# A change to a kernel

A Trainium2 kernel in raw Bass. Each change is traced through the code before it is run; then its result is given, and at the end why.

## The inputs

From the reference program:

~~~python
kernel_name = 'mk_gnn_preln_d4_gnn_r8_20fe96'
~~~

The reference program's inputs, by name, type and shape:

~~~text
x: float32 [6250, 128]
src: int32 [106250]
dst: int32 [106250]
L0_gnn_mlp_w1: float32 [256, 64]
L0_gnn_mlp_b1: float32 [64]
L0_gnn_mlp_w2: float32 [64, 1]
L0_gnn_mlp_b2: float32 [1]
L0_gnn_conv_w: float32 [128, 128]
L0_gnn_conv_b: float32 [128]
L1_gnn_W1: float32 [128, 256]
L1_gnn_b1: float32 [256]
L1_gnn_W2: float32 [256, 128]
L1_gnn_b2: float32 [128]
L2_gnn_Wm1: float32 [128, 256]
L2_gnn_bm1: float32 [256]
L2_gnn_Wm2: float32 [256, 128]
L2_gnn_bm2: float32 [128]
L2_gnn_Wn1: float32 [256, 256]
L2_gnn_bn1: float32 [256]
L2_gnn_Wn2: float32 [256, 128]
L2_gnn_bn2: float32 [128]
L3_gnn_W0: float32 [128, 128]
L3_gnn_b0: float32 [128]
L3_gnn_W1: float32 [128, 128]
L3_gnn_b1: float32 [128]
L3_gnn_W2: float32 [128, 128]
L3_gnn_b2: float32 [128]
~~~

## The kernel

This version passes the check below. Parts that the changes do not touch are left out, as marked.

~~~python
import concourse.bass as bass
from concourse import mybir
from contextlib import ExitStack
P = 128
N = 6250
E = 106250
D = 128
MH = 64
HID = 256
EPS = 1e-5
WIN_SHIFT = 7
NW = -(-N // P)
CB = 5
NC = -(-NW // CB)
NB = NC * CB
CN = CB * P
T = -(-E // P)
TC = -(-T // P)
TPAD = TC * P
STEPS = T + NW - 1
S = 4
RING = 6
# ... lines 23 to 25 left out
KEYS = 4
NORMS = 4
GROUPS = -(-STEPS // S)
# ... lines 29 to 34 stand in the diff
EARLIER = len(SETS) - 1
# ... lines 36 to 38 left out
RUN = 1024
RUN_TILES = RUN // P
RUNS = -(-E // RUN)
SLOTS = RUNS - 1
RA = RUNS // S
COLS = RUNS * RUN_TILES
# ... lines 45 to 56 left out
def after(eng, sem, value):
    if value > 0:
        eng.wait_ge(sem, value)
def pipeline(count, stages):
    for at in range(count + max(lag for lag, _ in stages)):
        for lag, stage in stages:
            if 0 <= at - lag < count:
                stage(at - lag)
class Own:
    def __init__(self, eng, sem):
        self.eng, self.sem, self.n = eng, sem, 0
    def done(self, instruction):
        instruction.then_inc(self.sem, 1)
        self.n += 1
    def wait(self):
        self.eng.wait_ge(self.sem, self.n)
def build(nc, a, out):
# ... lines 74 to 80 stand in the diff
    key_list = nc.dram_tensor("key_list", (KPAD, P), f32, kind="Internal").ap()
    adj = nc.dram_tensor("adj", (BLOCKS * P << ROW_BITS, 1), f16, kind="Internal").ap()
    adj_rows = adj.rearrange("(w p r) o -> w p (r o)", p=P, r=1 << ROW_BITS)
    with ExitStack() as ctx, ExitStack() as early:
        def sb(name, shape, dt=f32, at=ctx):
            return at.enter_context(nc.sbuf_tensor(name, shape, dt))
        def sem(name):
            return ctx.enter_context(nc.semaphore(name))
        x = sb("x", [P, NB, D])
        acc = sb("acc", [P, NB, D])
# ... lines 91 to 97 left out
        ident = sb("ident", [P, P])
# ... lines 99 to 102 left out
        room = spare_sum[:, :, :].rearrange("p c j -> p (c j)").bitcast(f32)
# ... lines 104 to 111 stand in the diff
        w_up2 = sb("w_L2_gnn_Wn1", [P, 2, HID])
        w_down = {n: sb("w_" + n, [P, 2, D]) for n in ("L1_gnn_W2", "L2_gnn_Wm2", "L2_gnn_Wn2")}
        b_row = {n: sb("b_" + n, [P, D]) for n in ("L0_gnn_conv_b", "L1_gnn_b2", "L2_gnn_bm2", "L2_gnn_bn2",
                                                   "L3_gnn_b0", "L3_gnn_b1", "L3_gnn_b2")}
        b_col = {n: sb("b_" + n, [P, 2]) for n in ("L1_gnn_b1", "L2_gnn_bm1", "L2_gnn_bn1")}
        b_mlp1 = sb("b_mlp1", [P, MH])
        w_mlp2 = sb("w_mlp2", [P, MH])
        b_mlp2 = sb("b_mlp2", [P, 1])
        half_b2 = sb("half_b2", [P, 1])
        src_of = sb("src_of", [P, KPAD], i32, early)
        local_dst = sb("local_dst", [P, KPAD], f32, early)
        window_of = sb("window_of", [P, KPAD], i32, early)
        weight = sb("weight", [P, KPAD], f32, early)
        tile_of = sb("tile_of", [P, TC], i32, early)
        h = sb("h", [P, NB, D], f32, early)
        dst_mlp = sb("dst_mlp", [P, NB, PARTS, MH], bf16, early)
        key = sb("key", [P, KPAD], f32, early)
        key_row = sb("key_row", [P, KEYS, S, P], f32, early)
        chunk_of = sb("chunk_of", [P, KPAD], f32, early)
# ... lines 131 to 145 left out
        ones = sb("ones", [P, P], f32, early)
# ... lines 147 to 153 left out
        rest = sb("rest", [P, 2, S], f32, early)
        weight_parts = sb("weight_parts", [P, 2, S, PARTS + 1], bf16, early)
        logit = sb("logit", [P, 2, S], f32, early)
        tanh_half = sb("tanh_half", [P, 2, S], f32, early)
# ... lines 158 to 176 stand in the diff
            onehot = sb("onehot", [P, SUMS, S, P], f32, turned)
# ... lines 178 to 201 left out
        stats_d = sb("stats_d", [P, nc.vector.BN_STATS_DIM])
# ... lines 203 to 212 stand in the diff
        ps_onehot_t = ps[:, 0:2 * BANK].bitcast(bf16).rearrange("p (r n) -> p r n", r=2)[:, :, 0:S * P].rearrange(
            "p r (s e) -> p r s e", s=S)
        ps_mlp = ps[:, 4 * BANK:6 * BANK].rearrange("p (r s m) -> p r s m", r=2, m=MH)
# ... lines 216 to 232 stand in the diff
        ps_down = ps[:, 5 * BANK:5 * BANK + D]
        def signals(name):
            return dict(
                fed=sem(name + "_fed"),
                turned=sem(name + "_turned"),
                turned_sb=sem(name + "_turned_sb"),
                multiplied=sem(name + "_multiplied"),
                taken=sem(name + "_taken"),
                written=sem(name + "_written"),
                stored=sem(name + "_stored"),
                variances=sem(name + "_variances"),
                roots=sem(name + "_roots"),
# ... lines 245 to 251 stand in the diff
        UPDATE = dict(kind="update", up=w_up2, up_b=b_col["L2_gnn_bn1"], down=w_down["L2_gnn_Wn2"])
# ... lines 253 to 255 left out
        LAYER = [GCN1, MESSAGE, UPDATE, GCN3A, GCN3B, GCN3C]
# ... lines 257 to 259 left out
        iotas = sem("iotas")
        prep = sem("prep")
        reached_set = sem("reached_set")
        tiles_counted = sem("tiles_counted")
        tile_of_set = sem("tile_of_set")
        steps_in = sem("steps_in")
        rows_f_set = sem("rows_f_set")
# ... lines 267 to 274 stand in the diff
        passed = sem("passed")
        inverses = sem("inverses")
        degree_roots = sem("degree_roots")
        in_sets_set = sem("in_sets_set")
        combined = sem("combined")
        spared = sem("spared")
        needed_counted = sem("needed_counted")
        needed_set = sem("needed_set")
        rows_n_set = sem("rows_n_set")
# ... lines 284 to 335 left out
        d_root = sem("d_root")
# ... lines 337 to 344 stand in the diff
            return range(SCATTERS * g // GROUPS, SCATTERS * (g + 1) // GROUPS)
# ... lines 346 to 366 left out
        def _(sp):
# ... lines 368 to 374 stand in the diff
            sp.wait_ge(pads_set, 2)
            for e, name in enumerate(("src", "dst")):
                sp.dma_start(rows_i[0:rest_rows, e, TC - 1, :],
# ... lines 378 to 397 stand in the diff
            sp.wait_ge(zero_set, 1)
            for g in range(GROUPS):
                rows_gathered(sp, g)
                sp.dma_start(h_rows[g].rearrange("p (s d) -> p s d", s=S), rows_0[:, g % RING, :, MH:MH + D]).then_inc(rows_kept[g % RING], 16)
# ... lines 402 to 439 left out
            for b in range(DB - 5, DB):
# ... lines 441 to 447 stand in the diff
        @block.gpsimd
        def _(pool):
            nc.gpsimd.iota(step_iota[:, :], [[1, KPAD]], base=0, channel_multiplier=0,
                           allow_small_or_imprecise_dtypes=True).then_inc(iotas, 1)
            nc.gpsimd.iota(tile_iota[:, :], [[P, TC]], base=0, channel_multiplier=1,
                           allow_small_or_imprecise_dtypes=True).then_inc(iotas, 1)
# ... lines 454 to 469 left out
            nc.gpsimd.affine_select(out=shift[:, :], in_=shift[:, :], compare_op=ALU.not_equal, fill=-1.0, base=1,
                                    pattern=[[-1, P]], channel_multiplier=1).then_inc(iotas, 1)
            nc.gpsimd.iota(dump[:, :], [[1, S]], base=DUMP * P, channel_multiplier=1 << ROW_BITS).then_inc(iotas, 1)
            nc.gpsimd.iota(dump_f[:, :], [[1, S]], base=DUMP * P, channel_multiplier=1 << ROW_BITS,
                           allow_small_or_imprecise_dtypes=True).then_inc(iotas, 1)
            nc.gpsimd.iota(spare_row[:, :, :], [[1, SLOTS], [0, RUN_TILES]], base=SPARE * P, channel_multiplier=0,
# ... lines 476 to 487 stand in the diff
                after(pool, rows_kept[g % RING], 16 * (g // RING))
                for s in range(S):
                    k = g * S + s
                    nc.gpsimd.indirect_dma_start(out=rows_0[:, g % RING, s, :], out_offset=None, in_=table[:, :],
                                                 in_offset=bass.IndirectOffsetOnAxis(ap=src_of[:, k:k + 1], axis=0)).then_inc(gathered[g % RING], 16)
            def scatter(g):
                pool.wait_ge(deduped, g + 1)
                for s in range(S):
                    k = g * S + s
# ... lines 497 to 503 stand in the diff
            for g in range(SCATTERS):
# ... lines 505 to 535 stand in the diff
                nc.scalar.copy(onehot_t[:, g % 2], ps_onehot_t[:, g % 2]).then_inc(e_turned_sb, 1)
# ... lines 537 to 540 left out
            def tanh_group(g):
                act.wait_ge(e_logit, g + 1)
                after(act, e_weight, g - 1)
# ... lines 544 to 550 stand in the diff
            nc.scalar.activation(dinv[:, :, :], dinv[:, :, :], ACT.Sqrt).then_inc(degree_roots, 1)
# ... lines 552 to 601 left out
                    take_root()
# ... lines 603 to 622 stand in the diff
            last.then_inc(nat_turned, 1)
# ... lines 624 to 645 stand in the diff
                    after(pe, p["turned_sb"], i)
                    for b in range(CB):
                        last = nc.tensor.transpose(ps_t[:, b * P:(b + 1) * P], chunk[:, b, :], ident[:, :])
                    last.then_inc(p["turned"], 1)
                def multiply(i):
                    after(pe, p["turned_sb"], i + 1)
                    after(pe, p["taken"], i)
                    for b in range(CB):
                        last = nc.tensor.matmul(ps_out[:, b, :], chunk_t[:, b * P:(b + 1) * P], p["conv"][:, :],
                                                start=True, stop=True)
                    last.then_inc(p["multiplied"], 1)
                pipeline(NC, [(0, turn), (1, multiply)])
# ... lines 658 to 690 left out
            def sum_rows(g):
                pe.wait_ge(onehots, GROUPS + g + 1)
                after(pe, added, (g - SUMS + 1) * S)
                pe.wait_ge(rows_back[g % RING], 16 * (g // RING + 1))
                for s in range(S):
                    last = nc.tensor.matmul(products[:, g % SUMS, s, :], onehot[:, g % SUMS, s, :], rows[:, g % RING, s, :],
# ... lines 697 to 705 stand in the diff
            pipeline(GROUPS, [(4, sum_degrees), (1, dst_half), (0, turn_onehots)])
# ... lines 707 to 769 left out
                    last = nc.tensor.matmul(ps_down, source_t[:, 0, :], one["conv"][:, :], start=True, stop=True)
# ... lines 771 to 797 left out
        def _(dve):
            made = [0]
            def link(instruction):
                made[0] += 1
                instruction.then_inc(prep, 1)
                dve.wait_ge(prep, made[0])
# ... lines 804 to 818 stand in the diff
                last = nc.vector.tensor_scalar(reached[:, c, :], step_iota[:, :], last_step[:, c:c + 1], None, ALU.is_gt)
            last.then_inc(reached_set, 1)
            for n in range(EARLIER):
# ... lines 822 to 837 stand in the diff
            dve.wait_ge(nat_changes, 1)
            nc.vector.tensor_scalar(changed[:, :].rearrange("p (h k) -> p h k", h=2), ps_changes, 0.0, None,
                                    ALU.not_equal).then_inc(changed_set, 1)
            of_runs = dst_nat[:, RUN_TILES:COLS].rearrange("p (n t) -> p n t", t=RUN_TILES)
# ... lines 842 to 851 stand in the diff
            nc.vector.tensor_copy(src_i[:, :], src_nat[:, :])
# ... lines 853 to 867 left out
            for k in range(2):
                at = COLS - 1 - (1 - k) * S
# ... lines 870 to 872 left out
            link(nc.vector.scalar_tensor_tensor(src_nat[:, :].rearrange("p (h k) -> p h k", h=2), ps_runs, float(1 << ROW_BITS),
                                                src_nat[:, :].rearrange("p (h k) -> p h k", h=2), ALU.mult, ALU.add))
# ... lines 875 to 893 stand in the diff
                return dinv[:, n, bass.ds(i * CB, CB)].unsqueeze(2).to_broadcast([P, CB, D])
            def row(b, m=D):
                return b[:, :].unsqueeze(1).to_broadcast([P, CB, m])
            def normalize(p, i, own, into):
                dve.sem_inc(passed, 1)
                for b in range(CB):
                    last = nc.vector.bn_stats(stats[:, b, :], x[:, bass.ds(i * CB + b, 1), :].rearrange("p o d -> p (o d)"))
                own.done(last)
                own.wait()
                dve.sem_inc(passed, 1)
                for b in range(CB):
                    last = nc.vector.bn_aggr(moments[:, b, :], stats[:, b, :])
                own.done(last)
                own.wait()
                nc.vector.tensor_scalar(rstd[:, :], moments[:, :, 1], EPS, None, ALU.add).then_inc(p["variances"], 1)
                after(dve, p["roots"], i + 1)
                own.done(nc.vector.reciprocal(rstd[:, :], rstd[:, :]))
                own.wait()
                for b in range(CB):
                    last = nc.vector.tensor_scalar(into[:, b, :], x[:, bass.ds(i * CB + b, 1), :].rearrange("p o d -> p (o d)"),
                                                   moments[:, b, 0:1], rstd[:, b:b + 1], ALU.subtract, ALU.mult)
                own.done(last)
                own.wait()
            def chunks(p, pre_item, post_item):
                own_pre, own_post = Own(dve, p["own_pre"]), Own(dve, p["own_post"])
                def pre_stage(i):
                    pre_item(i, own_pre)
                def post_stage(i):
                    after(dve, p["multiplied"], i + 1)
                    post_item(i, own_post)
                pipeline(NC, [(0, pre_stage), (1, post_stage)])
# ... lines 925 to 949 stand in the diff
# ... lines 950 to 983 left out
            def write_weights(g):
# ... lines 985 to 992 left out
                nc.vector.tensor_tensor(left, now, split[:, :, 0], ALU.subtract).then_inc(splitting, 1)
                dve.wait_ge(splitting, g * 4 + 3)
# ... lines 995 to 1001 stand in the diff
            for part in range(1, PARTS):
                nc.vector.tensor_tensor(deg[:, :, 0], deg[:, :, 0], deg[:, :, part], ALU.add).then_inc(inverses, 1)
                dve.wait_ge(inverses, part)
            both = deg[:, :, 0:PARTS + 1:PARTS].rearrange("p b c -> p c b")
            nc.vector.tensor_scalar(deg_ok[:, :, :], both, 1.0, 0.0, ALU.add, ALU.is_gt)
            nc.vector.tensor_scalar(dinv[:, :, :], both, 1.0, 1e-30, ALU.add, ALU.max).then_inc(inverses, 1)
# ... lines 1008 to 1055 left out
                nc.vector.tensor_tensor(chunk[:, :, :], some(acc, i), inverse(0, i), ALU.mult).then_inc(CONV0["fed"], 1)
# ... lines 1057 to 1071 left out
                nc.vector.tensor_tensor(to[2], table_f[:, :, :], to[1], ALU.subtract).then_inc(CONV0["written"], 1)
# ... lines 1073 to 1186 left out
~~~

## The check

Each version is built for the chip and then run in the instruction-level simulator with its race detector on. The run must end, and the outputs must be finite and agree with the reference within bounds. A version can fail by a data race, a semaphore race, a deadlock, NaN or inf, wrong values, a read of memory that it has not written, or a refusal by the build. The simulator fills memory that was never written with NaN and refuses most reads of bytes that still belong to an earlier tile.

## Change 1, to the kernel above

~~~diff
--- before.py
+++ after.py
@@ -29,6 +29,10 @@
 KPAD = TPAD
 FAR = 1 << 20
 PARTS = 3
+MB = 4
+MC = -(-NW // MB)
+STAT = ((0, 24), (24, NW))
+X_PIECES = ((0, 12), (12, 24), (24, 36), (36, N // P))
 assert KPAD >= GROUPS * S and 1 << WIN_SHIFT == P
 DB = -(-N // P)
 SETS = ((0, 28), (28, 38), (38, 44), (44, 47), (47, DB))
@@ -74,7 +78,7 @@
     f32, i32, bf16, f16 = mybir.dt.float32, mybir.dt.int32, mybir.dt.bfloat16, mybir.dt.float16
     ALU, ACT, AX = mybir.AluOpType, mybir.ActivationFunctionType, mybir.AxisListType
     ENG = mybir.EngineType
-    table = nc.dram_tensor("table", (NB * P, MH + D), f32, kind="Internal").ap()
+    table = nc.dram_tensor("table", (NW * P, MH + D), f32, kind="Internal").ap()
     h_rows = nc.dram_tensor("h_rows", (GROUPS, P, S * D), f32, kind="Internal").ap()
     low_list = nc.dram_tensor("low_list", (KPAD, P), bf16, kind="Internal").ap()
     edge_list = [nc.dram_tensor(n, (TPAD, P), i32, kind="Internal").ap() for n in ("src_list", "dst_list")]
@@ -104,8 +108,23 @@
         chunk = room[:, 0:CN].rearrange("p (b d) -> p b d", b=CB)
         chunk_t = room[:, CN:2 * CN]
         table_f = room[:, 2 * CN:3 * CN].rearrange("p (b d) -> p b d", b=CB)
-        dst_rest, src_mlp = (room[:, 2 * CN + k * CB * MH:2 * CN + (k + 1) * CB * MH].rearrange("p (b m) -> p b m", b=CB)
-                             for k in range(2))
+        node_pre = room[:, 0:2 * MB * D].rearrange("p (r b d) -> p r b d", r=2, b=MB)
+        node_t = room[:, 2 * MB * D:4 * MB * D].rearrange("p (r n) -> p r n", r=2)
+        at = 4 * MB * D
+        dst_rest = room[:, at:at + MB * MH].rearrange("p (b m) -> p b m", b=MB)
+        at += MB * MH
+        node_stats = room[:, at:at + NW * nc.vector.BN_STATS_DIM].rearrange("p (b c) -> p b c", b=NW)
+        at += NW * nc.vector.BN_STATS_DIM
+        node_moments = room[:, at:at + NW * nc.vector.BN_AGGR_DIM].rearrange("p (b c) -> p b c", b=NW)
+        at += NW * nc.vector.BN_AGGR_DIM
+        node_rstd = room[:, at:at + NW]
+        at += NW
+        shift = room[:, at:at + P]
+        at += P
+        upto = room[:, at:at + P // 2].bitcast(bf16)
+        at += P // 2
+        ones_b = room[:, at:at + P // 2].bitcast(bf16)
+        assert at + P // 2 <= DB * P // 2
         w_mlp_cat = sb("w_mlp_cat", [P, 2 * MH])
         w_conv = {n: sb("w_" + n, [P, D]) for n in ("L0_gnn_conv_w", "L3_gnn_W0", "L3_gnn_W1", "L3_gnn_W2")}
         w_up = {n: sb("w_" + n, [P, HID]) for n in ("L1_gnn_W1", "L2_gnn_Wm1")}
@@ -158,19 +177,14 @@
         with ExitStack() as first:
             step_iota = sb("step_iota", [P, KPAD], f32, first)
             window_f = sb("window_f", [P, KPAD], f32, first)
-            shift = sb("shift", [P, P], f32, first)
-            upto = sb("upto", [P, P], bf16, first)
-            rows_n = sb("rows_n", [P, 2, TC, P], f32, first)
+            under_rows = sb("under_rows", [P, RING * S * (MH + D) - 2 * KPAD], f32, first)
+            carried = sb("carried", [P, SLOTS * RUN_TILES], f32, first)
+            spare_row = sb("spare_row", [P, SLOTS, RUN_TILES], f32, first)
+            place_n = sb("place_n", [P, KPAD], i32, first)
+            changed = sb("changed", [P, KPAD], bf16, first)
+            late = sb("late", [P, SLOTS], f32, first)
             src_nat = sb("src_nat", [P, KPAD], f32, first)
-            dst_nat = sb("dst_nat", [P, KPAD], f32, first)
-            changed = sb("changed", [P, KPAD], bf16, first)
-            carried = sb("carried", [P, SLOTS * RUN_TILES], f32, first)
-            late = sb("late", [P, EARLIER, SLOTS], f32, first)
-            spare_row = sb("spare_row", [P, SLOTS, RUN_TILES], f32, first)
-        place_n = step_iota.ap().bitcast(i32)
-        src_i, dst_i = (rows_n[:, e, :, :].rearrange("p c j -> p (c j)").bitcast(i32) for e in range(2))
-        low_i = src_i.rearrange("p (c j) -> p c j", c=TC)
-        low_b = rows_n[:, 1, :, :].rearrange("p c j -> p (c j)").bitcast(bf16)[:, 0:TC * P].rearrange("p (c j) -> p c j", c=TC)
+        dst_nat = weight
         key_rows = src_nat[:, :].rearrange("p (c j) -> p c j", c=TC)
         with ExitStack() as turned:
             rows = sb("rows", [P, RING, S, D], f32, turned)
@@ -203,10 +217,18 @@
         moments_d = sb("moments_d", [P, nc.vector.BN_AGGR_DIM])
         rstd_d = sb("rstd_d", [P, 1])
         zero16 = slot_of[:, :, :].rearrange("p w j -> p (w j)").bitcast(f16)
-        rows_i = h.ap().rearrange("p b d -> p (b d)").bitcast(i32)[:, 0:2 * TC * P].rearrange(
-            "p (e c j) -> p e c j", e=2, c=TC)
-        reached = acc.ap().rearrange("p b d -> p (b d)")[:, 0:TC * KPAD].rearrange("p (c k) -> p c k", c=TC)
-        rows_f = acc.ap().rearrange("p b d -> p (b d)")[:, 0:2 * TC * P].rearrange("p (e c j) -> p e c j", e=2, c=TC)
+        rows_i = key_row.ap().rearrange("p r s e -> p (r s e)").bitcast(i32)[:, 0:2 * TC * P].rearrange("p (e c j) -> p e c j", e=2, c=TC)
+        spot = acc.ap().rearrange("p b d -> p (b d)")
+        REACHED = TC * KPAD // 2
+        reached = spot[:, 0:REACHED].bitcast(bf16).rearrange("p (c k) -> p c k", c=TC)
+        rows_f = spot[:, 0:2 * TC * P].rearrange("p (e c j) -> p e c j", e=2, c=TC)
+        rows_s = rows_f.bitcast(i32)
+        low_i = spot[:, 2 * TC * P:3 * TC * P].bitcast(i32).rearrange("p (c j) -> p c j", c=TC)
+        low_b = spot[:, 3 * TC * P:3 * TC * P + TC * P // 2].bitcast(bf16).rearrange("p (c j) -> p c j", c=TC)
+        rows_n = rows_f
+        src_i, dst_i = (rows_n[:, e, :, :].rearrange("p c j -> p (c j)").bitcast(i32) for e in range(2))
+        src_mlp = spot[:, REACHED:REACHED + NW * MH].rearrange("p (b m) -> p b m", b=NW)
+        assert 3 * TC * P + TC * P // 2 <= REACHED and REACHED + NW * MH <= NB * D
         ps = ctx.enter_context(nc.psum_tensor("ps", [P, 4096], f32))
         BANK = 512
         products = ps[:, 0:SUMS * BANK].rearrange("p (r s d) -> p r s d", r=SUMS, s=S)
@@ -216,17 +238,19 @@
         ps_deg = ps[:, 6 * BANK:6 * BANK + NW * (PARTS + 1)]
         ps_inv = ps[:, 4 * BANK:8 * BANK].rearrange("p (r h n) -> p r h n", r=2, h=2)[:, :, :, 0:S // 2 * PARTS * DB].rearrange(
             "p r h (s t c) -> p r h s t c", s=S // 2, t=PARTS)
+        ps_node_t = ps[:, 0:2 * BANK].rearrange("p (r n) -> p r n", r=2)
+        ps_node = ps[:, 2 * BANK:4 * BANK].rearrange("p (r b d) -> p r b d", r=2, b=MB)
         ps_t = ps[:, 0:CN]
         ps_out = ps[:, 2 * BANK:2 * BANK + CN].rearrange("p (b d) -> p b d", b=CB)
-        ps_tile_halves = ps[:, 0:2 * BANK].rearrange("p (h k) -> p h k", h=2)[:, :, 0:KPAD // 2]
-        ps_tile_t = ps[:, 2 * BANK:2 * BANK + TC]
-        ps_edges = ps[:, 3 * BANK:3 * BANK + 2 * TC * P].rearrange("p (e k) -> p e k", e=2)
-        ps_changes = ps[:, 3 * BANK:5 * BANK].rearrange("p (h k) -> p h k", h=2)[:, :, 0:KPAD // 2]
-        ps_runs = ps[:, 5 * BANK:7 * BANK].rearrange("p (h k) -> p h k", h=2)[:, :, 0:KPAD // 2]
-        ps_keys = ps[:, 3 * BANK:3 * BANK + KPAD]
-        ps_carry_b = ps[:, 7 * BANK:7 * BANK + SLOTS]
-        ps_needed = ps[:, 7 * BANK + P + 1:7 * BANK + P + 1 + EARLIER]
-        ps_carry_p = ps[:, 7 * BANK + P:7 * BANK + P + 1]
+        ps_tile_halves = ps[:, 4 * BANK:6 * BANK].rearrange("p (h k) -> p h k", h=2)[:, :, 0:KPAD // 2]
+        ps_tile_t = ps[:, 6 * BANK:6 * BANK + TC]
+        ps_needed = ps[:, 7 * BANK:7 * BANK + EARLIER]
+        ps_edges = ps[:, 4 * BANK:4 * BANK + 2 * TC * P].rearrange("p (e k) -> p e k", e=2)
+        ps_changes = ps[:, 4 * BANK:6 * BANK].rearrange("p (h k) -> p h k", h=2)[:, :, 0:KPAD // 2]
+        ps_runs = ps_changes
+        ps_keys = ps[:, 4 * BANK:4 * BANK + KPAD]
+        ps_carry_b = ps[:, 6 * BANK:6 * BANK + SLOTS]
+        ps_carry_p = ps[:, 7 * BANK:7 * BANK + 1]
         ps_sum = [ps[:, k * BANK:k * BANK + PARTS * D] for k in range(3)]
         ps_turn = ps[:, 3 * BANK:3 * BANK + 2 * D].rearrange("p (n d) -> p n d", n=2)
         ps_up = ps[:, 4 * BANK:4 * BANK + 2 * D].rearrange("p (h d) -> p h d", h=2)
@@ -245,7 +269,6 @@
                 own_pre=sem(name + "_own_pre"),
                 own_post=sem(name + "_own_post"),
             )
-        MLP = dict(signals("mlp"), turned_as="relu", conv=w_mlp_cat)
         CONV0 = dict(signals("conv0"), conv=w_conv["L0_gnn_conv_w"])
         GCN1 = dict(kind="gcn1", up=w_up["L1_gnn_W1"], up_b=b_col["L1_gnn_b1"], down=w_down["L1_gnn_W2"])
         MESSAGE = dict(kind="message", up=w_up["L2_gnn_Wm1"], up_b=b_col["L2_gnn_bm1"], down=w_down["L2_gnn_Wm2"])
@@ -267,8 +290,22 @@
         edges_turned = sem("edges_turned")
         steps_set = sem("steps_set")
         x_pad_set = sem("x_pad_set")
-        x_in = sem("x_in")
+        x_in = [sem(f"x_in{k}") for k in range(len(X_PIECES))]
+        node_weights_in = sem("node_weights_in")
         weights_in = sem("weights_in")
+        variances = sem("variances")
+        roots_set = sem("roots_set")
+        node_own = sem("node_own")
+        node_fed = sem("node_fed")
+        h_set = sem("h_set")
+        node_turned = sem("node_turned")
+        node_turned_sb = sem("node_turned_sb")
+        node_multiplied = sem("node_multiplied")
+        first_parts = sem("first_parts")
+        node_taken = sem("node_taken")
+        src_mlp_set = sem("src_mlp_set")
+        node_left = sem("node_left")
+        node_table_stored = sem("node_table_stored")
         low_set = sem("low_set")
         low_stored = sem("low_stored")
         inverses_split = sem("inverses_split")
@@ -337,8 +374,12 @@
         d_own = sem("d_own")
         out_set = sem("out_set")
         out_stored = sem("out_stored")
-        LOADS = 2 + len(w_conv) + len(w_up) + len(w_down) + 1 + len(b_row) + 2 * len(b_col) + 3
+        NODE_LOADS = 5
+        LOADS = len(w_conv) + len(w_up) + len(w_down) + 1 + len(b_row) + 2 * len(b_col)
+        STEPS_READ = 8
         block = ctx.enter_context(nc.Block())
+        def node_blocks(i):
+            return i * MB, min((i + 1) * MB, NW)
         def rows_gathered(eng, g):
             eng.wait_ge(gathered[g % RING], 16 * S * (g // RING + 1))
         def counted(g):
@@ -368,7 +409,6 @@
             full = (TC - 1) * P
             rest_rows = E // P - full
             whole = N // P
-            sp.dma_start(x[:, 0:whole, :], a["x"][0:whole * P, :].rearrange("(b p) d -> p b d", p=P)).then_inc(x_in, 16)
             for e, name in enumerate(("src", "dst")):
                 sp.dma_start(rows_i[:, e, 0:TC - 1, :],
                              a[name][0:full * P].rearrange("(c p j) -> p c j", p=P, j=P)).then_inc(rows_in, 16)
@@ -378,20 +418,25 @@
                              a[name][full * P:(full + rest_rows) * P].rearrange("(p j) -> p j", j=P)).then_inc(rows_in, 16)
                 sp.dma_start(rows_i[rest_rows:rest_rows + 1, e, TC - 1, 0:E % P],
                              a[name][(full + rest_rows) * P:E].rearrange("(p j) -> p j", p=1)).then_inc(rows_in, 16)
+            for k, (b0, b1) in enumerate(X_PIECES):
+                sp.dma_start(x[:, b0:b1, :], a["x"][b0 * P:b1 * P, :].rearrange("(b p) d -> p b d", p=P)).then_inc(x_in[k], 16)
             sp.wait_ge(x_pad_set, 1)
-            sp.dma_start(x[0:N % P, whole, :], a["x"][whole * P:N, :]).then_inc(x_in, 16)
+            sp.dma_start(x[0:N % P, whole, :], a["x"][whole * P:N, :]).then_inc(x_in[-1], 16)
             sp.wait_ge(rows_in, 16 * 6)
             for e in range(2):
                 sp.dma_start(edge_list[e].rearrange("(c p) j -> p c j", p=P), rows_i[:, e, :, :]).then_inc(lists_stored, 16)
+            for i in range(MC):
+                b0, b1 = node_blocks(i)
+                to = table[b0 * P:b1 * P, :].rearrange("(b p) d -> p b d", p=P)
+                sp.wait_ge(h_set, i + 1)
+                sp.dma_start(to[:, :, MH:MH + D], h[:, b0:b1, :]).then_inc(node_table_stored, 16)
+                sp.wait_ge(src_mlp_set, i + 1)
+                sp.dma_start(to[:, :, 0:MH], src_mlp[:, b0:b1, :]).then_inc(node_table_stored, 16)
+                if i == STEPS_READ:
+                    sp.wait_ge(low_set, 1)
+                    sp.dma_start(low_list.rearrange("(c p) j -> p c j", p=P), low_b[:, :, :]).then_inc(low_stored, 16)
             sp.wait_ge(key_rows_set, 1)
             sp.dma_start(key_list.rearrange("(c p) j -> p c j", p=P), key_rows[:, :, :]).then_inc(keys_stored, 16)
-            sp.wait_ge(low_set, 1)
-            sp.dma_start(low_list.rearrange("(c p) j -> p c j", p=P), low_b[:, :, :]).then_inc(low_stored, 16)
-            for i in range(NC):
-                to = table[i * CN:(i + 1) * CN, :].rearrange("(b p) d -> p b d", p=P)
-                sp.wait_ge(MLP["written"], i + 1)
-                sp.dma_start(to[:, :, 0:MH], src_mlp[:, :, :]).then_inc(MLP["stored"], 16)
-                sp.dma_start(to[:, :, MH:MH + D], h[:, i * CB:(i + 1) * CB, :]).then_inc(MLP["stored"], 16)
             sp.wait_ge(keys_stored, 16)
             for n in range(counted(2).stop):
                 load_keys(sp, n)
@@ -441,7 +486,7 @@
                 sp.wait_ge(out_set, b + 1)
                 rows_here = min(P, N - b * P)
                 sp.dma_start(out[b * P:b * P + rows_here, :], x[0:rows_here, b, :]).then_inc(out_stored, 16)
-            sp.wait_ge(MLP["stored"], 32 * NC)
+            sp.wait_ge(node_table_stored, 32 * MC)
             sp.wait_ge(low_stored, 16)
             sp.wait_ge(lists_stored, 32)
             sp.wait_ge(out_stored, 16 * DB)
@@ -476,12 +521,13 @@
                            allow_small_or_imprecise_dtypes=True).then_inc(iotas, 1)
             nc.gpsimd.iota(chunk_iota[:, :, :], [[0, PARTS], [1, DB]], base=0, channel_multiplier=0,
                            allow_small_or_imprecise_dtypes=True).then_inc(iotas, 1)
+            nc.gpsimd.memset(ones_b, 1.0).then_inc(iotas, 1)
             nc.gpsimd.memset(zero16, 0.0).then_inc(zero_set, 1)
             pool.wait_ge(tile_of_set, 1)
             pool.wait_ge(lists_stored, 32)
             for e in range(2):
                 for c in range(TC):
-                    nc.gpsimd.indirect_dma_start(out=rows_i[:, e, c, :], out_offset=None, in_=edge_list[e][:, :],
+                    nc.gpsimd.indirect_dma_start(out=rows_s[:, e, c, :], out_offset=None, in_=edge_list[e][:, :],
                                                  in_offset=bass.IndirectOffsetOnAxis(ap=tile_of[:, c:c + 1], axis=0)).then_inc(steps_in, 16)
             def gather(g):
                 after(pool, e_pre, g - RING + 1)
@@ -497,7 +543,8 @@
                     after(pool, scattered[s], 16 * g)
                     nc.gpsimd.indirect_dma_start(out=adj[:, :], out_offset=bass.IndirectOffsetOnAxis(ap=place[:, k:k + 1], axis=0),
                                                  in_=count16[:, k:k + 1], in_offset=None, compute_op=ALU.add).then_inc(scattered[s], 16)
-            pool.wait_ge(MLP["stored"], 32 * NC)
+            pool.wait_ge(steps_set, 1)
+            pool.wait_ge(node_table_stored, 32 * MC)
             for g in range(GROUPS):
                 gather(g)
             pool.wait_ge(zeroed, 16 * (BLOCKS + 1))
@@ -505,31 +552,44 @@
                 scatter(g)
         @block.scalar
         def _(act):
-            loads = [(w_mlp_cat[:, 0:MH], a["L0_gnn_mlp_w1"][0:D, :]), (w_mlp_cat[:, MH:2 * MH], a["L0_gnn_mlp_w1"][D:2 * D, :])]
-            loads += [(w[:, :], a[n][:, :]) for n, w in list(w_conv.items()) + list(w_up.items())]
+            node_loads = [(w_mlp_cat[:, 0:MH], a["L0_gnn_mlp_w1"][0:D, :]), (w_mlp_cat[:, MH:2 * MH], a["L0_gnn_mlp_w1"][D:2 * D, :]),
+                          (b_mlp1[:, :], a["L0_gnn_mlp_b1"].partition_broadcast(P)),
+                          (w_mlp2[:, :], a["L0_gnn_mlp_w2"].rearrange("m o -> (m o)").partition_broadcast(P)),
+                          (b_mlp2[:, :], a["L0_gnn_mlp_b2"].partition_broadcast(P))]
+            for where, what in node_loads:
+                act.dma_start(where, what).then_inc(node_weights_in, 16)
+            loads = [(w[:, :], a[n][:, :]) for n, w in list(w_conv.items()) + list(w_up.items())]
             loads += [(w[:, :, :], a[n].rearrange("(h p) d -> p h d", p=P)) for n, w in list(w_down.items()) + [("L2_gnn_Wn1", w_up2)]]
             loads += [(b[:, :], a[n].partition_broadcast(P)) for n, b in b_row.items()]
             loads += [(b[:, k:k + 1], a[n][k * P:(k + 1) * P].rearrange("(p o) -> p o", o=1)) for n, b in b_col.items() for k in range(2)]
-            loads += [(b_mlp1[:, :], a["L0_gnn_mlp_b1"].partition_broadcast(P)),
-                      (w_mlp2[:, :], a["L0_gnn_mlp_w2"].rearrange("m o -> (m o)").partition_broadcast(P)),
-                      (b_mlp2[:, :], a["L0_gnn_mlp_b2"].partition_broadcast(P))]
             for where, what in loads:
                 act.dma_start(where, what).then_inc(weights_in, 16)
+            for n, (b0, b1) in enumerate(STAT):
+                act.wait_ge(variances, n + 1)
+                nc.scalar.activation(node_rstd[:, b0:b1], node_rstd[:, b0:b1], ACT.Sqrt).then_inc(roots_set, 1)
+            def relu_nodes(i):
+                b0, b1 = node_blocks(i)
+                act.wait_ge(node_fed, i + 1)
+                nc.scalar.activation(h[:, b0:b1, :], node_pre[:, i % 2, 0:b1 - b0, :], ACT.Relu).then_inc(h_set, 1)
+            def copy_nodes(i):
+                b0, b1 = node_blocks(i)
+                act.wait_ge(node_turned, i + 1)
+                after(act, node_multiplied, i - 1)
+                nc.scalar.activation(node_t[:, i % 2, 0:(b1 - b0) * P], ps_node_t[:, i % 2, 0:(b1 - b0) * P], ACT.Relu).then_inc(node_turned_sb, 1)
+            def take_first_part(i):
+                b0, b1 = node_blocks(i)
+                act.wait_ge(src_mlp_set, i + 1)
+                nc.scalar.copy(dst_mlp[:, b0:b1, 0, :], ps_node[:, i % 2, 0:b1 - b0, MH:2 * MH]).then_inc(first_parts, 1)
+            pipeline(MC, [(0, relu_nodes), (0, copy_nodes), (2, take_first_part)])
             def dense(p):
                 def copy_turned(i):
                     after(act, p["turned"], i + 1)
                     after(act, p["multiplied"], i)
-                    if p.get("turned_as") == "relu":
-                        nc.scalar.activation(chunk_t[:, :], ps_t, ACT.Relu).then_inc(p["turned_sb"], 1)
-                    else:
-                        nc.scalar.copy(chunk_t[:, :], ps_t).then_inc(p["turned_sb"], 1)
+                    nc.scalar.copy(chunk_t[:, :], ps_t).then_inc(p["turned_sb"], 1)
                 def take_roots(i):
                     after(act, p["variances"], i + 1)
                     nc.scalar.activation(rstd[:, :], rstd[:, :], ACT.Sqrt).then_inc(p["roots"], 1)
-                if p is MLP:
-                    pipeline(NC, [(0, take_roots), (0, copy_turned)])
-                else:
-                    pipeline(NC, [(0, copy_turned), (1, take_roots)])
+                pipeline(NC, [(0, copy_turned), (1, take_roots)])
             def copy_onehot(g):
                 act.wait_ge(e_turned, g + 1)
                 after(act, e_dst, g - 1)
@@ -544,7 +604,6 @@
                 nc.scalar.activation(tanh_half[:, g % 2], logit[:, g % 2], ACT.Tanh, bias=half_b2[:, 0:1],
                                      scale=0.5).then_inc(e_tanh, 1)
             act.wait_ge(weights_in, 16 * LOADS)
-            dense(MLP)
             act.wait_ge(steps_set, 1)
             pipeline(GROUPS, [(1, copy_onehot), (3, tanh_group), (2, gelu_group)])
             act.wait_ge(inverses, PARTS)
@@ -603,20 +662,45 @@
             behind(LAYERS - 1, DB - 1)
         @block.tensor
         def _(pe):
-            pe.wait_ge(iotas, 15)
+            pe.wait_ge(iotas, 16)
             pe.wait_ge(reached_set, 1)
             for k0 in range(0, KPAD, KPAD // 2):
                 for c in range(TC):
-                    nc.tensor.matmul(ps_tile_halves[:, k0 // (KPAD // 2), :], ones[:, :], reached[:, c, k0:k0 + KPAD // 2],
+                    nc.tensor.matmul(ps_tile_halves[:, k0 // (KPAD // 2), :], ones_b, reached[:, c, k0:k0 + KPAD // 2],
                                      start=(c == 0), stop=(c == TC - 1))
             for k in range(TC):
                 for c in range(TC):
-                    last = nc.tensor.matmul(ps_tile_t[:, k:k + 1], reached[:, c, k * P:(k + 1) * P], ones[:, 0:1],
+                    last = nc.tensor.matmul(ps_tile_t[:, k:k + 1], reached[:, c, k * P:(k + 1) * P], ones_b[:, 0:1],
                                             start=(c == 0), stop=(c == TC - 1))
             last.then_inc(tiles_counted, 1)
             pe.wait_ge(in_sets_set, 1)
             nc.tensor.matmul(ps_needed, ones[:, :], in_sets_p[:, :], start=True, stop=True).then_inc(needed_counted, 1)
+            def turn_nodes(i):
+                b0, b1 = node_blocks(i)
+                pe.wait_ge(node_fed, i + 1)
+                after(pe, node_turned_sb, i - 1)
+                for b in range(b1 - b0):
+                    last = nc.tensor.transpose(ps_node_t[:, i % 2, b * P:(b + 1) * P], node_pre[:, i % 2, b, :], ident[:, :])
+                last.then_inc(node_turned, 1)
+            def multiply_nodes(i):
+                b0, b1 = node_blocks(i)
+                pe.wait_ge(node_turned_sb, i + 1)
+                after(pe, node_taken, i - 1)
+                after(pe, first_parts, i - 1)
+                for b in range(b1 - b0):
+                    last = nc.tensor.matmul(ps_node[:, i % 2, b, :], node_t[:, i % 2, b * P:(b + 1) * P], w_mlp_cat[:, :], start=True, stop=True)
+                last.then_inc(node_multiplied, 1)
+            def turn_steps(i):
+                if i == STEPS_READ:
+                    pe.wait_ge(rows_f_set, 1)
+                    for e in range(2):
+                        for c in range(TC):
+                            last = nc.tensor.transpose(ps_edges[:, e, c * P:(c + 1) * P], rows_f[:, e, c, :], ident[:, :])
+                    last.then_inc(edges_turned, 1)
+            pe.wait_ge(node_weights_in, 16 * NODE_LOADS)
+            pipeline(MC, [(0, turn_nodes), (1, multiply_nodes), (1, turn_steps)])
             pe.wait_ge(rows_n_set, 1)
+            pe.wait_ge(steps_set, 1)
             for e in range(2):
                 for c in range(TC):
                     last = nc.tensor.transpose(ps_edges[:, e, c * P:(c + 1) * P], rows_n[:, e, c, :], ident[:, :])
@@ -624,22 +708,17 @@
             pe.wait_ge(nat_set, 1)
             ends = dst_nat[:, RUN_TILES - 1:RUN_TILES - 1 + RUN_TILES * SLOTS:RUN_TILES]
             for k in range(2):
-                nc.tensor.matmul(ps_changes[:, k, :], shift[:, :], dst_nat[:, k * (KPAD // 2):(k + 1) * (KPAD // 2)], start=True, stop=True)
+                nc.tensor.matmul(ps_changes[:, k, :], shift, dst_nat[:, k * (KPAD // 2):(k + 1) * (KPAD // 2)], start=True, stop=True)
             nc.tensor.matmul(ps_carry_b, ident[:, P - 1:P].to_broadcast([P, P]), ends, start=True, stop=True)
             nc.tensor.matmul(ps_carry_p[0:SLOTS, :], ends, ident[:, P - 1:P], start=True, stop=True).then_inc(nat_changes, 1)
             pe.wait_ge(changed_set, 1)
             for k in range(2):
-                last = nc.tensor.matmul(ps_runs[:, k, :], upto[:, :], changed[:, k * (KPAD // 2):(k + 1) * (KPAD // 2)], start=True, stop=True)
+                last = nc.tensor.matmul(ps_runs[:, k, :], upto, changed[:, k * (KPAD // 2):(k + 1) * (KPAD // 2)], start=True, stop=True)
             last.then_inc(runs_counted, 1)
             pe.wait_ge(keys_set, 1)
             for c in range(TC):
                 last = nc.tensor.transpose(ps_keys[:, c * P:(c + 1) * P], key[:, c * P:(c + 1) * P], ident[:, :])
             last.then_inc(keys_turned, 1)
-            pe.wait_ge(rows_f_set, 1)
-            for e in range(2):
-                for c in range(TC):
-                    last = nc.tensor.transpose(ps_edges[:, e, c * P:(c + 1) * P], rows_f[:, e, c, :], ident[:, :])
-            last.then_inc(edges_turned, 1)
             def dense(p):
                 def turn(i):
                     after(pe, p["fed"], i + 1)
@@ -697,9 +776,6 @@
                                             start=True, stop=True)
                 last.then_inc(summed, 1)
             pe.wait_ge(weights_in, 16 * LOADS)
-            pe.wait_ge(steps_set, 1)
-            dense(MLP)
-            pe.wait_ge(MLP["taken"], NC)
             pe.wait_ge(zero_set, 1)
             add_no_degrees(True)
             pe.wait_ge(degrees_set, 1)
@@ -804,15 +880,15 @@
             nc.vector.memset(rows_i[:, 0, TC - 1, :], 0).then_inc(pads_set, 1)
             nc.vector.memset(rows_i[:, 1, TC - 1, :], FAR).then_inc(pads_set, 1)
             nc.vector.memset(x[:, N // P:NB, :], 0.0).then_inc(x_pad_set, 1)
+            nc.vector.memset(h[:, NW:NB, :], 0.0)
             nc.vector.memset(deg[:, :, :], 0.0)
             nc.vector.memset(key[:, COLS:KPAD], 0.0)
             nc.vector.memset(place[:, COLS:KPAD], 0)
             link(nc.vector.memset(weight_parts[:, :, :, :], 1.0))
             dve.wait_ge(rows_in, 16 * 6)
-            nc.vector.tensor_copy(rows_n[:, :, :, :], rows_i[:, :, :, :]).then_inc(rows_n_set, 1)
             link(nc.vector.tensor_scalar(last_window_i[:, :], rows_i[:, 1, :, P - 1], WIN_SHIFT, None, ALU.arith_shift_right))
             link(nc.vector.tensor_copy(last_window[:, :], last_window_i[:, :]))
-            dve.wait_ge(iotas, 15)
+            dve.wait_ge(iotas, 16)
             link(nc.vector.scalar_tensor_tensor(last_step[:, :], last_window[:, :], float(NW - 1), tile_iota[:, :],
                                                 ALU.min, ALU.add))
             for c in range(TC):
@@ -822,16 +898,81 @@
                 last = nc.vector.tensor_scalar(in_sets[:, n, :], last_window[:, :], float(SETS[n][1]), None, ALU.is_lt)
             link(last)
             nc.vector.tensor_reduce(in_sets_p[:, :], in_sets[:, :, :], AX.X, ALU.add).then_inc(in_sets_set, 1)
+            def node_stats_of(n):
+                for b in range(*STAT[n]):
+                    last = nc.vector.bn_stats(node_stats[:, b, :], x[:, b, :])
+                link(last)
+                for b in range(*STAT[n]):
+                    last = nc.vector.bn_aggr(node_moments[:, b, :], node_stats[:, b, :])
+                link(last)
+                b0, b1 = STAT[n]
+                nc.vector.tensor_scalar(node_rstd[:, b0:b1], node_moments[:, b0:b1, 1], EPS, None, ALU.add).then_inc(variances, 1)
+            def invert_roots(n):
+                b0, b1 = STAT[n]
+                dve.wait_ge(roots_set, n + 1)
+                link(nc.vector.reciprocal(node_rstd[:, b0:b1], node_rstd[:, b0:b1]))
+            for k in range(2):
+                dve.wait_ge(x_in[k], 16)
+            node_stats_of(0)
+            dve.wait_ge(tiles_counted, 1)
+            nc.vector.tensor_copy(tile_of[:, :], ps_tile_t).then_inc(tile_of_set, 1)
+            dve.wait_ge(x_in[2], 16)
+            dve.wait_ge(x_in[3], 32)
+            node_stats_of(1)
+            invert_roots(0)
+            link(nc.vector.tensor_tensor(window_f[:, :].rearrange("p (h k) -> p h k", h=2),
+                                         step_iota[:, :].rearrange("p (h k) -> p h k", h=2), ps_tile_halves, ALU.subtract))
+            nc.vector.tensor_copy(window_of[:, :], window_f[:, :])
             dve.wait_ge(needed_counted, 1)
             link(nc.vector.tensor_copy(needed[:, :], ps_needed))
             link(nc.vector.tensor_scalar(needed[:, :], needed[:, :], BATCH_SHIFT, None, ALU.arith_shift_right))
             link(nc.vector.tensor_scalar(needed[:, :], needed[:, :], float(16 * RUN_TILES), float(16 * RUN_TILES), ALU.mult, ALU.add))
             nc.vector.tensor_scalar(needed[:, :], needed[:, :], 16 * SCATTERS, None, ALU.min).then_inc(needed_set, 1)
-            dve.wait_ge(tiles_counted, 1)
-            nc.vector.tensor_copy(tile_of[:, :], ps_tile_t).then_inc(tile_of_set, 1)
-            link(nc.vector.tensor_tensor(window_f[:, :].rearrange("p (h k) -> p h k", h=2),
-                                         step_iota[:, :].rearrange("p (h k) -> p h k", h=2), ps_tile_halves, ALU.subtract))
-            nc.vector.tensor_copy(window_of[:, :], window_f[:, :])
+            invert_roots(1)
+            left = [0]
+            def leave(instruction):
+                left[0] += 1
+                instruction.then_inc(node_left, 1)
+                dve.wait_ge(node_left, left[0])
+            def norm_nodes(i):
+                b0, b1 = node_blocks(i)
+                after(dve, node_turned, i - 1)
+                after(dve, h_set, i - 1)
+                for b in range(b0, b1):
+                    last = nc.vector.tensor_scalar(node_pre[:, i % 2, b - b0, :], x[:, b, :], node_moments[:, b, 0:1], node_rstd[:, b:b + 1],
+                                                   ALU.subtract, ALU.mult)
+                last.then_inc(node_fed, 1)
+            def take_src(i):
+                b0, b1 = node_blocks(i)
+                dve.wait_ge(node_multiplied, i + 1)
+                nc.vector.tensor_tensor(src_mlp[:, b0:b1, :], ps_node[:, i % 2, 0:b1 - b0, 0:MH],
+                                        b_mlp1[:, :].unsqueeze(1).to_broadcast([P, b1 - b0, MH]), ALU.add).then_inc(src_mlp_set, 1)
+            def split_nodes(i):
+                b0, b1 = node_blocks(i)
+                rest = dst_rest[:, 0:b1 - b0, :]
+                dve.wait_ge(first_parts, i + 1)
+                nc.vector.tensor_tensor(rest, ps_node[:, i % 2, 0:b1 - b0, MH:2 * MH], dst_mlp[:, b0:b1, 0, :], ALU.subtract).then_inc(node_taken, 1)
+                dve.wait_ge(node_taken, i + 1)
+                leave(nc.vector.tensor_copy(dst_mlp[:, b0:b1, 1, :], rest))
+                leave(nc.vector.tensor_tensor(dst_mlp[:, b0:b1, 2, :], rest, dst_mlp[:, b0:b1, 1, :], ALU.subtract))
+            def read_steps(i):
+                if i == STEPS_READ:
+                    dve.wait_ge(steps_in, 16 * 2 * TC)
+                    link(nc.vector.tensor_scalar(low_i[:, :, :], rows_s[:, 0, :, :], P - 1, None, ALU.bitwise_and))
+                    nc.vector.tensor_copy(low_b[:, :, :], low_i[:, :, :]).then_inc(low_set, 1)
+                    nc.vector.tensor_copy(rows_f, rows_s).then_inc(rows_f_set, 1)
+            def take_steps(i):
+                if i == STEPS_READ:
+                    dve.wait_ge(edges_turned, 1)
+                    link(nc.vector.tensor_copy(src_of[:, :], ps_edges[:, 0, :]))
+                    nc.vector.scalar_tensor_tensor(local_dst[:, :], window_f[:, :], -float(P), ps_edges[:, 1, :],
+                                                   ALU.mult, ALU.add).then_inc(steps_set, 1)
+            dve.wait_ge(node_weights_in, 16 * NODE_LOADS)
+            pipeline(MC, [(3, split_nodes), (0, norm_nodes), (0, read_steps), (2, take_src), (3, take_steps)])
+            nc.vector.tensor_copy(rows_n, rows_i).then_inc(rows_n_set, 1)
+            link(nc.vector.tensor_scalar(place_n[:, :], src_of[:, :], WIN_SHIFT, None, ALU.arith_shift_right))
+            nc.vector.tensor_copy(chunk_of[:, :], place_n[:, :])
+            link(nc.vector.tensor_scalar(half_b2[:, :], b_mlp2[:, :], 0.5, None, ALU.mult))
             dve.wait_ge(nat_turned, 1)
             nc.vector.tensor_copy(src_nat[:, :], ps_edges[:, 0, :])
             nc.vector.tensor_copy(dst_nat[:, :], ps_edges[:, 1, :]).then_inc(nat_set, 1)
@@ -842,10 +983,11 @@
             in_runs = carried[:, :].rearrange("p (n t) -> p n t", t=RUN_TILES)
             nc.vector.tensor_copy(carry_p[0:SLOTS, :], ps_carry_p[0:SLOTS, :])
             nc.vector.tensor_tensor(in_runs, of_runs, ps_carry_b.unsqueeze(2).to_broadcast([P, SLOTS, RUN_TILES]), ALU.is_equal)
-            for n in range(EARLIER):
-                link(nc.vector.tensor_scalar(late[:, n, :], ps_carry_b, float(P * SETS[n][1]), float(P), ALU.is_ge, ALU.mult))
-                link(nc.vector.tensor_tensor(spare_row[:, :, :], spare_row[:, :, :],
-                                             late[:, n, :].unsqueeze(2).to_broadcast([P, SLOTS, RUN_TILES]), ALU.add))
+            link(nc.vector.tensor_scalar(late[:, :], ps_carry_b, float(P * SETS[0][1]), None, ALU.is_ge))
+            for n in range(1, EARLIER):
+                link(nc.vector.scalar_tensor_tensor(late[:, :], ps_carry_b, float(P * SETS[n][1]), late[:, :], ALU.is_ge, ALU.add))
+            link(nc.vector.scalar_tensor_tensor(spare_row[:, :, :], late[:, :].unsqueeze(2).to_broadcast([P, SLOTS, RUN_TILES]), float(P),
+                                                spare_row[:, :, :], ALU.mult, ALU.add))
             link(nc.vector.tensor_tensor(spare_row[:, :, :], spare_row[:, :, :], of_runs, ALU.subtract))
             link(nc.vector.tensor_tensor(spare_row[:, :, :], spare_row[:, :, :], in_runs, ALU.mult))
             link(nc.vector.tensor_tensor(of_runs, of_runs, spare_row[:, :, :], ALU.add))
@@ -875,19 +1017,6 @@
             nc.vector.tensor_copy(by_group(key), by_tile(src_nat)).then_inc(keys_set, 1)
             dve.wait_ge(keys_turned, 1)
             nc.vector.tensor_copy(key_rows[:, :, :].rearrange("p c j -> p (c j)"), ps_keys).then_inc(key_rows_set, 1)
-            dve.wait_ge(steps_in, 16 * 2 * TC)
-            nc.vector.tensor_copy(rows_f, rows_i[:, :, :, :]).then_inc(rows_f_set, 1)
-            link(nc.vector.tensor_scalar(low_i[:, :, :], rows_i[:, 0, :, :], P - 1, None, ALU.bitwise_and))
-            nc.vector.tensor_copy(low_b[:, :, :], low_i[:, :, :]).then_inc(low_set, 1)
-            dve.wait_ge(edges_turned, 1)
-            link(nc.vector.tensor_copy(src_of[:, :], ps_edges[:, 0, :]))
-            nc.vector.scalar_tensor_tensor(local_dst[:, :], window_f[:, :], -float(P), ps_edges[:, 1, :],
-                                           ALU.mult, ALU.add).then_inc(steps_set, 1)
-            link(nc.vector.tensor_scalar(place_n[:, :], src_of[:, :], WIN_SHIFT, None, ALU.arith_shift_right))
-            nc.vector.tensor_copy(chunk_of[:, :], place_n[:, :])
-            dve.wait_ge(weights_in, 16 * LOADS)
-            link(nc.vector.tensor_scalar(half_b2[:, :], b_mlp2[:, :], 0.5, None, ALU.mult))
-            dve.wait_ge(x_in, 32)
             def some(t, i):
                 return t[:, bass.ds(i * CB, CB), :]
             def inverse(n, i):
@@ -925,25 +1054,6 @@
             def take(p, i, instruction):
                 instruction.then_inc(p["taken"], 1)
                 after(dve, p["taken"], i + 1)
-            def mlp_pre(i, own):
-                after(dve, MLP["turned"], i)
-                normalize(MLP, i, own, chunk)
-                nc.vector.tensor_scalar(some(h, i), chunk[:, :, :], 0.0, None, ALU.max).then_inc(MLP["fed"], 1)
-            def mlp_post(i, own):
-                after(dve, MLP["stored"], i * 32)
-                nc.vector.tensor_tensor(src_mlp[:, :, :], ps_out[:, :, 0:MH], row(b_mlp1, MH), ALU.add).then_inc(MLP["written"], 1)
-                own.done(nc.vector.tensor_copy(dst_rest[:, :, :], ps_out[:, :, MH:2 * MH]))
-                own.wait()
-                for part in range(PARTS):
-                    to = dst_mlp[:, bass.ds(i * CB, CB), part, :]
-                    if part < PARTS - 1:
-                        own.done(nc.vector.tensor_copy(to, dst_rest[:, :, :]))
-                        own.wait()
-                        own.done(nc.vector.tensor_tensor(dst_rest[:, :, :], dst_rest[:, :, :], to, ALU.subtract))
-                        own.wait()
-                    else:
-                        nc.vector.tensor_copy(to, dst_rest[:, :, :]).then_inc(MLP["taken"], 1)
-            chunks(MLP, mlp_pre, mlp_post)
             def dedupe(n):
                 j = n % 2
                 dve.wait_ge(key_row_in[n % KEYS], 16 * (n // KEYS + 1))
@@ -995,7 +1105,6 @@
                 nc.vector.tensor_copy(split[:, :, 1], left).then_inc(splitting, 1)
                 dve.wait_ge(splitting, g * 4 + 4)
                 nc.vector.tensor_tensor(split[:, :, 2], left, split[:, :, 1], ALU.subtract).then_inc(e_weight, 1)
-            dve.wait_ge(steps_set, 1)
             pipeline(GROUPS, [(4, write_weights), (3, reduce_logits), (2, add_halves), (0, write_onehots)])
             dve.wait_ge(degrees_set, 2)
             link(nc.vector.tensor_copy(deg[:, 0:NW, :], ps_deg.rearrange("p (w c) -> p w c", w=NW)))
~~~

### Trace

1. The hunks in order.
- Constants: `MB = 4`, `MC` = 13, `STAT`, `X_PIECES`; `table` shrinks to 49·128 rows.
- `room`: `node_pre`, `node_t`, `dst_rest`, statistics, `shift`, `upto`, `ones_b`.
- `first`: reshuffled; `dst_nat = weight`.
- `rows_i` moves to `key_row`; `reached` (bf16), `rows_f`, `rows_s`, `rows_n`, `low_i`, `low_b`, `src_mlp` alias `acc`.
- PSUM: `ps_node_t` banks 0-1, `ps_node` banks 2-3, preparation banks 4-7.
- Semaphores: `MLP` gone, `node_*` and `x_in[0..3]` added.
- SP: x in pieces, table stores per chunk.
- Pool: `ones_b` memset, gathers into `rows_s`, new waits.
- ACT, PE, DVE: node pipelines replace `dense(MLP)`; step reading moves inside; `late` folded.

2. Numbers. T = 831, TC = 7, KPAD = 896, RUNS = 104, SLOTS = 103, COLS = 832, DB = 49, EARLIER = 4. `room`: `at` runs 2048, 2304, then 49·6 and 49·2 (assuming dims 6 and 2) to 2696, 2745, `shift` 2745..2873, `upto` to 2937, `ones_b` to 3001 ≤ 3136. `rows_i` needs 1792 of 2048 words. In `acc`: REACHED = 3136, `low_b` ends at 2688 + 448 = 3136, `src_mlp` at 6272 ≤ 6400. Both asserts hold. SBUF `first` changes from a total holding `rows_n` (1792), `dst_nat` (896) to one holding `under_rows` (4608 − 1792 = 2816); the full sum cannot be formed.

3. `rows_s` over `reached`. Pool gathers after `tile_of_set`, which DVE gives after `tiles_counted`, attached to the last matmul reading `reached`. The Trainium skill (TensorE: Matmul & The Clock Gate) states that matmuls start and end in program order, so both groups have finished. `low_i`, `low_b` are written after `steps_in` 224, later still.

4. Node pipeline on DVE, order per `at`: split(at−3), norm(at), read_steps(at), take_src(at−2), take_steps(at−3). PE: turn(at), multiply(at−1), turn_steps(at−1). ACT: relu(at), copy(at), first_part(at−2).
- at 0: norm(0) needs nothing; relu(0), turn(0), copy(0) follow.
- at 2: norm(2) waits `node_turned` 1, `h_set` 1, freeing slot 0. take_src(0) waits `node_multiplied` 1; PE gives multiply(0) after turn(1), which needs `node_fed` 2, already given.
- multiply(2) (PE at 3, after turn(3)) needs `node_taken` 1, `first_parts` 1. DVE at 3 runs split(0), needing first_part(0), ACT at 2 after copy(2), which needs turn(2) and `node_multiplied` 1, and take_src(0). All earlier. No cycle.
- at 8: read_steps gives `rows_f_set`; turn_steps(8) at PE 9; take_steps(8) at DVE 11 waits `edges_turned`, which needs multiply(8), needing split(6) at DVE 9. Satisfied.
- last: chunk 12 holds block 48 alone; slices use `b1 - b0` = 1.

5. PSUM bank 2 + i%2: PE writes, take_src reads after `node_multiplied`, ACT reads after `src_mlp_set`, split reads after `first_parts`, multiply(i+2) after `node_taken` i+1. One engine at a time. `ps_node_t`: turn(i) waits `node_turned_sb` i−1; copy(i) waits `node_multiplied` i−1 for `node_t`. Ordered.

6. Banks 4-7 in preparation. `ps_edges` covers 2048..3840. turn_steps(8) overwrites `ps_tile_halves`, `ps_tile_t`, `ps_needed`; DVE read them under `link` or before later `link` waits, all ahead of `rows_f_set`. The DVE read of bank 6 (`tile_of`) runs beside the PE write of bank 7 only. The second transposes wait `steps_set`, behind a `link` on the `src_of` copy. `ps_changes` waits `nat_set`; `ps_runs` overwrites it after `changed_set`; the DVE reads of banks 6-7 may overlap that write of banks 4-5 without sharing a bank. `ps_keys` ends at 2944, bank 5.

7. read_steps: `low_i` is linked before `low_b` reads it. `tensor_copy(rows_f, rows_s)` converts i32 to f32 over identical addresses, an exact overlap, after the linked read of `rows_s`. Values reach FAR = 2^20 < 2^24. `tensor_copy(rows_n, rows_i)` rewrites the same bytes after take_steps waited `edges_turned`; closed by that wait. `low_b` lies outside 0..1792.

8. `dst_rest` across trips: split(i+1) writes `rest` after `leave` waited on the last reader. `place_n` has its own tensor; `chunk_of` reads after `link`.

9. `dst_nat = weight`. PE reads it until `nat_changes`; `write_weights` comes later on DVE. Any memset of `weight` would stand in lines left out; the printed memsets touch `weight_parts` only.

10. `first` against `turned` aliasing. `under_rows` pads so that 4608 words cover `step_iota`, `window_f` and itself, the size of `rows_0` [RING, S, 192]. Pool gathers into `rows_0` now wait `steps_set`, attached to the last reader of `window_f`. The allocation of `rows_0` and the rest is left out, so what overlays `src_nat` cannot be summed. Does a DVE write into those tensors wait for the `key_rows` store? Previously the whole MLP pass and `low_set` sat between; no printed wait on `keys_stored` exists on DVE before or after. `rows` (3072 words) and `onehot` follow; how far `onehot` reaches is undecided by printed lines.

11. SP semaphores. `node_table_stored` is waited only at 32·13 = 416, the full count. `x_in[3]` gets two DMAs and is waited at 32. `x_in[0..1]` cover blocks 0-23 for `STAT[0]`. Block 48 is memset then partly loaded after `x_pad_set`. LOADS dropped 2 + 3 = 5 loads, equal to NODE_LOADS. `iotas`: one new increment, both waits become 16, the total; `shift` and `upto` writes are among them.

12. SP order. At i = 8 SP waits `low_set`, given at DVE 8, before `src_mlp_set` 9 at DVE 10. `load_keys` writes `key_row`, now under `rows_i`. SP reaches it after `keys_stored`, hence after `key_rows_set`, which follows `nat_turned` and `rows_n_set`, covering the DVE read. The `edge_list` stores reading `rows_i`: Pool waits `lists_stored` 32, then `steps_in`, DVE, `low_set`, SP. Ordered through that chain.

13. Removed waits. PE lost `MLP["taken"]` NC before `add_no_degrees`. PE now passes `rows_n_set`, issued on DVE after split(12) with its `leave` waits, so banks 2-3 are free. Does `add_no_degrees` writing `ps_deg` (bank 6 onward, 196 words) or `ps_mlp` (banks 4-5) meet the DVE copy out of `ps_keys` (banks 4-5)? Formerly `rows_f_set` came after that copy and ordered PE; now PE goes from `keys_turned` to `weights_in`, `zero_set`, `add_no_degrees`. Bank 6 is clear: its reads precede `keys_set` via links. `dst_half` depends on onehots that DVE writes after the copy, but only in DVE order plus a later increment, which suffices through `e_turned_sb`. The increment of `degrees_set` is left out.

14. `src_mlp` and `rows_n` in `acc`, `node_*` in `room`: later writes of `acc` and the users of `spare_sum` are left out. `dst_mlp` block 49 stays unwritten; its reader is left out, and windows stop at NW − 1. The unsignalled `h[:, NW:NB]` memset is followed by a `link`.

15. Weighing. No printed line gives a certain fault. The riskiest new access is bank 2 + i%2 shared by three engines, closed by `act.wait_ge(src_mlp_set, i + 1)` and `after(pe, node_taken, i - 1)`. Possible faults rank: a race on the re-laid aliases of step 10 and 14, then SBUF space. The forecast is a pass, with moderate confidence.

Verdict before the run: it passes the check (chance of passing: 57 in 100).

### Result

The version passed the check. It also gave the right result on a Trainium2 chip.

## Why change 1 passed

A near version failed with a data race:

~~~text
PsumBankConflict: PSUM bank conflict (core 0): DVE READ(ps) and the earlier PE WRITE(ps) both use PSUM bank 6, partitions 0-31, and nothing orders them: the earlier instruction is PE instruction #64 and engine DVE is only synchronized with PE instructions through #63.
Prior Instruction I-16465 :  PE Matmult wait:S[in_sets_set]>=1 out=[dt.float32@ps_set+3079:[[4096, 128], [1, 4]]] in=[dt.float32@in_sets_p_set:[[4, 128], [1, 4]], dt.float32@ones_set:[[128, 128], [1, 128]]] start_tensor_calc=True stop_tensor_calc=True tile_size=(128, 128) tile_position=(0, 0)  update:S[needed_counted]++1
[cut]
~~~

From that version to this one (the hunks that bear on the fault; 4 others are left out):

~~~diff
--- before.py
+++ after.py
@@ -245,5 +245,5 @@
         ps_tile_halves = ps[:, 4 * BANK:6 * BANK].rearrange("p (h k) -> p h k", h=2)[:, :, 0:KPAD // 2]
         ps_tile_t = ps[:, 6 * BANK:6 * BANK + TC]
-        ps_needed = ps[:, 6 * BANK + TC:6 * BANK + TC + EARLIER]
+        ps_needed = ps[:, 7 * BANK:7 * BANK + EARLIER]
         ps_edges = ps[:, 4 * BANK:4 * BANK + 2 * TC * P].rearrange("p (e k) -> p e k", e=2)
         ps_changes = ps[:, 4 * BANK:6 * BANK].rearrange("p (h k) -> p h k", h=2)[:, :, 0:KPAD // 2]
~~~

The exposed place is the early read `nc.vector.tensor_copy(tile_of[:, :], ps_tile_t)` of bank 6. The kernel before the change waited on `needed_counted` ahead of it. The change moves it ahead of that wait, so only `tiles_counted` guards it, and the PE matmul into `ps_needed`, released by `in_sets_set`, may run beside it.

The line that keeps this right is `ps_needed = ps[:, 7 * BANK:7 * BANK + EARLIER]`. The matmul writes words 3584 to 3587 in bank 7, while the copy reads words 3072 to 3078 in bank 6.

The near version put `ps_needed` at `6 * BANK + TC` = 3079, the offset printed for I-16465, which waits on `in_sets_set` and increments `needed_counted`. The matmuls before it number 2·7 + 7·7 = 63. That fits the message: DVE is synchronized through #63, where `tiles_counted` is attached, and the write is #64. The printed part of the message does not name the DVE read; in the printed code the `tile_of` copy is the only DVE read of bank 6 between the waits on `tiles_counted` and `needed_counted`.

The columns were disjoint, which does not help. The rule comes from the Trainium skill (PSUM — Partial Sum Buffer): two engines on one bank and quadrant at once collide even at different addresses, so the guard goes by bank. The message applies the same rule. The near version on a chip: not run.

The trace in hindsight. Step 6 decided it: the `tile_of` read of bank 6 meets only the write of bank 7. Step 15 ranked bank 2 + i%2 as riskier; the near run failed first on bank 6.

Step 9 is false in "the printed memsets touch `weight_parts` only". They also cover `rows_i`, `x`, `h`, `deg`, `key`, `place`, `ones_b` and `zero16`. None touches `weight`, so its conclusion stands.

Step 2 assumed dims 6 and 2. Steps 9, 10, 13 and 14 rested on left-out lines, as did the `upto` write in step 11.

The build settles SBUF space and the asserts. The race detector found nothing in the aliases of steps 10 and 14.

To carry over. When a change repacks small PSUM results and moves a read ahead of a wait, list the PE writes that can still be in flight at that read. Check that each lies in another bank or is covered by a semaphore, since disjoint columns of one bank and quadrant still collide.
